# Routed-expert gates moved from SBUF into the accumulator's PSUM bank, with the accumulator halved and the ordering between ScalarE, VectorE and TensorE reworked

A Trainium2 kernel in raw Bass, reviewed for correctness before it was run.

## The reference

~~~python
import numpy as np
import jax
import jax.numpy as jnp
def _softmax(x, axis=-1):
    return jax.nn.softmax(x, axis=axis)
def _gelu(x):
    return jax.nn.gelu(x, approximate=True)
def _silu(x):
    return jax.nn.silu(x)
def _sigmoid(x):
    return jax.nn.sigmoid(x)
def _layernorm(x, axis=-1, eps=1e-05):
    m = jnp.mean(x, axis=axis, keepdims=True)
    v = jnp.var(x, axis=axis, keepdims=True)
    return (x - m) / jnp.sqrt(v + eps)
def _scatter_add(tgt, idx, src, axis=0):
    return tgt.at[idx].add(src)
def _segment_sum(src, seg, n):
    return jax.ops.segment_sum(src, seg, n)
kernel_name = 'mk_prb_d1_jaxref_r8_38553f'
def setup_inputs(seed: int=0):
    np.random.seed(seed)
    _w = jnp.asarray
    def _L0_attn_setup():
        import jax, jax.numpy as jnp
        import numpy as np
        N_EMBD = 128
        N_HEAD = 16
        HORIZON = 64
        HS = N_EMBD // N_HEAD
        BD = max(HS // 4, 16)
        def _windows(t, delta):
            B, nh, T, D = t.shape
            padded = jnp.pad(t, ((0, 0), (0, 0), (delta - 1, 0), (0, 0)))
            idx = jnp.arange(T)[:, None] + jnp.arange(delta)[None, :]
            return padded[:, :, idx]
        key = jax.random.key(seed)
        ks = jax.random.split(key, 12)
        s = 0.02
        B, T = (2, 128)
        return {'x': jax.random.normal(ks[0], (B, T, N_EMBD), jnp.float32), 'W_disp': jax.random.normal(ks[1], (N_EMBD, N_HEAD * BD), jnp.float32) * s, 'W_val': jax.random.normal(ks[2], (N_EMBD, N_EMBD), jnp.float32) * s, 'rel_pos_emb': jax.random.normal(ks[3], (HORIZON, BD), jnp.float32) * s, 'W_strain': jax.random.normal(ks[4], (BD, BD), jnp.float32) * s, 'W_pos': jax.random.normal(ks[5], (BD, BD), jnp.float32) * s, 'W_bond': jax.random.normal(ks[6], (BD, 1), jnp.float32) * s, 'W_dmg': jax.random.normal(ks[7], (BD, BD), jnp.float32) * s, 'b_dmg': jnp.zeros((BD,), jnp.float32), 'W_dmg_out': jax.random.normal(ks[8], (BD, 1), jnp.float32) * s, 'b_dmg_out': jnp.full((1,), -3.0, jnp.float32), 'W_cproj': jax.random.normal(ks[9], (N_EMBD, N_EMBD), jnp.float32) * s}
    _L0_attn_in = _L0_attn_setup()
    def _L0_ffn_setup():
        import jax, jax.numpy as jnp
        import numpy as np
        NUM_EXPERTS = 160
        TOP_K = 8
        ROUTED_SCALE = 2.5
        HIDDEN = 128
        INTER = 64
        key = jax.random.key(seed)
        ks = jax.random.split(key, 7)
        B, S = (1, 256)
        return {'hidden_states': jax.random.normal(ks[0], (B, S, HIDDEN), dtype=jnp.float32), 'router_w': jax.random.normal(ks[1], (NUM_EXPERTS, HIDDEN), dtype=jnp.float32) * 0.02, 'expert_bias': jnp.zeros((NUM_EXPERTS,), dtype=jnp.float32), 'w_gate': jax.random.normal(ks[2], (NUM_EXPERTS, INTER, HIDDEN), dtype=jnp.float32) * 0.02, 'w_down': jax.random.normal(ks[3], (NUM_EXPERTS, HIDDEN, INTER), dtype=jnp.float32) * 0.02, 'w_gate_shared': jax.random.normal(ks[4], (INTER, HIDDEN), dtype=jnp.float32) * 0.02, 'w_down_shared': jax.random.normal(ks[5], (HIDDEN, INTER), dtype=jnp.float32) * 0.02}
    _L0_ffn_in = _L0_ffn_setup()
    _d = {'L0_attn_x': _L0_attn_in['x'], 'L0_attn_W_disp': _L0_attn_in['W_disp'], 'L0_attn_W_val': _L0_attn_in['W_val'], 'L0_attn_rel_pos_emb': _L0_attn_in['rel_pos_emb'], 'L0_attn_W_strain': _L0_attn_in['W_strain'], 'L0_attn_W_pos': _L0_attn_in['W_pos'], 'L0_attn_W_bond': _L0_attn_in['W_bond'], 'L0_attn_W_dmg': _L0_attn_in['W_dmg'], 'L0_attn_b_dmg': _L0_attn_in['b_dmg'], 'L0_attn_W_dmg_out': _L0_attn_in['W_dmg_out'], 'L0_attn_b_dmg_out': _L0_attn_in['b_dmg_out'], 'L0_attn_W_cproj': _L0_attn_in['W_cproj'], 'L0_ffn_router_w': _L0_ffn_in['router_w'], 'L0_ffn_expert_bias': _L0_ffn_in['expert_bias'], 'L0_ffn_w_gate': _L0_ffn_in['w_gate'], 'L0_ffn_w_down': _L0_ffn_in['w_down'], 'L0_ffn_w_gate_shared': _L0_ffn_in['w_gate_shared'], 'L0_ffn_w_down_shared': _L0_ffn_in['w_down_shared']}
    _x0 = _d['L0_attn_x']
    _d['L0_attn_x'] = jax.random.normal(jax.random.fold_in(jax.random.key(seed), 1), (8, 1024, 128), dtype=_x0.dtype)
    del _x0
    return _d
def reference(L0_attn_x, L0_attn_W_disp, L0_attn_W_val, L0_attn_rel_pos_emb, L0_attn_W_strain, L0_attn_W_pos, L0_attn_W_bond, L0_attn_W_dmg, L0_attn_b_dmg, L0_attn_W_dmg_out, L0_attn_b_dmg_out, L0_attn_W_cproj, L0_ffn_router_w, L0_ffn_expert_bias, L0_ffn_w_gate, L0_ffn_w_down, L0_ffn_w_gate_shared, L0_ffn_w_down_shared):
    def _L0_attn_ref(x, W_disp, W_val, rel_pos_emb, W_strain, W_pos, W_bond, W_dmg, b_dmg, W_dmg_out, b_dmg_out, W_cproj):
        import jax, jax.numpy as jnp
        import numpy as np
        N_EMBD = 128
        N_HEAD = 16
        HORIZON = 64
        HS = N_EMBD // N_HEAD
        BD = max(HS // 4, 16)
        def _windows(t, delta):
            B, nh, T, D = t.shape
            padded = jnp.pad(t, ((0, 0), (0, 0), (delta - 1, 0), (0, 0)))
            idx = jnp.arange(T)[:, None] + jnp.arange(delta)[None, :]
            return padded[:, :, idx]
        B, T, C = x.shape
        nh, bd, hs = (N_HEAD, BD, HS)
        delta = min(HORIZON, T)
        disp = (x @ W_disp).reshape(B, T, nh, bd).transpose(0, 2, 1, 3)
        val = (x @ W_val).reshape(B, T, nh, hs).transpose(0, 2, 1, 3)
        disp_win = _windows(disp, delta)
        val_win = _windows(val, delta)
        cmask = jnp.arange(T)[:, None] - delta + 1 + jnp.arange(delta)[None, :] >= 0
        strain = disp_win - disp[:, :, :, None, :]
        rel_emb = rel_pos_emb[:delta]
        bond_act = jax.nn.gelu(strain @ W_strain + rel_emb @ W_pos, approximate=False)
        bond_logits = (bond_act @ W_bond)[..., 0]
        damage_act = jax.nn.gelu(strain @ W_dmg + b_dmg, approximate=False)
        damage = jax.nn.sigmoid((damage_act @ W_dmg_out)[..., 0] + b_dmg_out[0])
        logits = bond_logits - 10.0 * damage
        logits = jnp.where(cmask[None, None], logits, -jnp.inf)
        weights = jax.nn.softmax(logits, axis=-1)
        out = jnp.einsum('bntd,bntde->bnte', weights, val_win)
        out = out.transpose(0, 2, 1, 3).reshape(B, T, C)
        return out @ W_cproj
    def _L0_ffn_ref(hidden_states, router_w, expert_bias, w_gate, w_down, w_gate_shared, w_down_shared):
        import jax, jax.numpy as jnp
        import numpy as np
        NUM_EXPERTS = 160
        TOP_K = 8
        ROUTED_SCALE = 2.5
        HIDDEN = 128
        INTER = 64
        B, S, H = hidden_states.shape
        x = hidden_states.reshape(-1, H)
        T = x.shape[0]
        logits = x @ router_w.T + expert_bias[None, :]
        probs = jax.nn.sigmoid(logits)
        top_w, top_idx = jax.lax.top_k(probs, TOP_K)
        top_w = top_w / (jnp.sum(top_w, axis=-1, keepdims=True) + 1e-09)
        top_w = top_w * ROUTED_SCALE
        combine = jnp.zeros((T, NUM_EXPERTS), dtype=x.dtype)
        combine = combine.at[jnp.arange(T)[:, None], top_idx].set(top_w)
        h1 = jax.nn.silu(jnp.einsum('th,eih->eti', x, w_gate))
        h1w = h1 * combine.T[:, :, None]
        routed = jnp.einsum('eti,ehi->th', h1w, w_down)
        shared = jax.nn.silu(x @ w_gate_shared.T) @ w_down_shared.T
        return (routed + shared).reshape(B, S, H)
    x = L0_attn_x
    xn = _layernorm(x, axis=-1)
    x = x + _L0_attn_ref(xn, L0_attn_W_disp, L0_attn_W_val, L0_attn_rel_pos_emb, L0_attn_W_strain, L0_attn_W_pos, L0_attn_W_bond, L0_attn_W_dmg, L0_attn_b_dmg, L0_attn_W_dmg_out, L0_attn_b_dmg_out, L0_attn_W_cproj) + _L0_ffn_ref(xn, L0_ffn_router_w, L0_ffn_expert_bias, L0_ffn_w_gate, L0_ffn_w_down, L0_ffn_w_gate_shared, L0_ffn_w_down_shared)
    return x
_drawn_inputs = setup_inputs
def setup_inputs(seed=0):
    import zlib
    import numpy as np
    out = dict(_drawn_inputs(seed))
    spreads = {'L0_attn_b_dmg': (0.0, 2.0), 'L0_ffn_expert_bias': (0.0, 0.57)}
    factors = {'L0_attn_W_disp': 8.0,
     'L0_attn_W_val': 7.937,
     'L0_attn_rel_pos_emb': 8.0,
     'L0_attn_W_strain': 8.0,
     'L0_attn_W_pos': 8.0,
     'L0_attn_W_bond': 8.0,
     'L0_attn_W_dmg': 8.0,
     'L0_attn_W_dmg_out': 8.0,
     'L0_attn_W_cproj': 7.934,
     'L0_ffn_router_w': 3.647,
     'L0_ffn_w_gate': 3.484,
     'L0_ffn_w_down': 3.466,
     'L0_ffn_w_gate_shared': 3.078,
     'L0_ffn_w_down_shared': 3.043}
    for name, (base, spread) in spreads.items():
        noise = np.random.default_rng([zlib.crc32(name.encode()), seed]).standard_normal(out[name].shape)
        drawn = base * np.exp(spread * noise) if base else spread * noise
        out[name] = jnp.asarray(drawn.astype(out[name].dtype))
    for name, factor in factors.items():
        out[name] = (out[name] * factor).astype(out[name].dtype)
    return out
~~~

## The kernel before

This version passed the check below.

Parts that the change does not touch are left out, as marked.

~~~python
from collections import namedtuple
from contextlib import ExitStack
import concourse.bass as bass
from concourse import mybir
F32 = mybir.dt.float32
BF16 = mybir.dt.bfloat16
I32 = mybir.dt.int32
U32 = mybir.dt.uint32
ALU = mybir.AluOpType
ACT = mybir.ActivationFunctionType
AX = mybir.AxisListType
P = 128
NEG = -1.0e30
LN_EPS = 1e-5
GATE_EPS = 1e-9
ROUTED_SCALE = 2.5
FAR = -1.0e9
TOPK = 8
POOL_ITEMS = (3,)
Programs = namedtuple("Programs", "sync gpsimd scalar vector tensor")
BIASED = (6, 14)
def moe_attention_layer(nc, x, w_dispT, w_val, relT, w_strain, w_pos, w_bond, w_dmg, b_dmg,
                        w_dmg_out, b_dmg_out, w_cproj, router_wT, expert_bias, w_expert,
                        w_gate_sharedT, w_down_sharedT, out):
    B, T, C = x.shape
    D, E = relT.shape[1], relT.shape[0]
    H = w_dispT.shape[0] // E
    HS = C // H
    NE = router_wT.shape[1]
    I = w_gate_sharedT.shape[1]
    HG = 2
    HH = H // HG
    TC = 512
    CB = T // TC
    NCH = B * CB
    J = TC // P
    NBLK = NCH * J
    NTOK = B * T
    PAD = D
    SW = TC + PAD
    NTILE = NTOK * TOPK // P + NE
    NSLOT = NTILE * P
    TB = 4
    NBATCH = NTILE // TB
    ZR = NSLOT // NCH // P
    BUF = 8
    BANDW = P * HH
    HALF = P // 2
    assert C == P and HH * E == P and D == HALF and NTILE % (BUF * TB) == 0
    with ExitStack() as ctx:
        def dram(name, shape, dt=F32):
            return nc.dram_tensor(name, shape, dt).ap()
        def sem(name):
            return ctx.enter_context(nc.semaphore(name))
# ... lines 55 to 79 left out
        def sb(name, shape, dt=F32, c=ctx):
            return c.enter_context(nc.sbuf_tensor(name, shape, dt))
        ident = sb("ident", [P, P])
        gates_all = sb("gates_all", [P, NBLK * TOPK])
        slots_all = sb("slots_all", [P, NBLK * TOPK])
# ... lines 85 to 106 left out
        with ExitStack() as c:
# ... lines 108 to 116 left out
            psw = c.enter_context(nc.psum_tensor("psw", [P, 5, 512], F32))
# ... lines 118 to 124 left out
            with nc.Block() as block:
# ... lines 126 to 147 left out
                def _(pool):
# ... lines 149 to 153 left out
                    pool.affine_select(out=bm[:], in_=bm[:], compare_op=ALU.is_ge, fill=0.0, base=E - 1,
                                       pattern=[[E, HH]], channel_multiplier=-1).then_inc(blockmask_ready, 1)
                    pool.memset(ident[:], 0.0).then_inc(pool_step, 1)
                    pool.memset(mask_sb[:], 0.0).then_inc(pool_step, 1)
                    pool.memset(tri[:], 1.0)
# ... lines 159 to 161 left out
                    pool.affine_select(out=mask_sb[:], in_=mask_sb[:], compare_op=ALU.is_ge, fill=NEG,
                                       base=-(D - 1), pattern=[[1, D]], channel_multiplier=1).then_inc(pool_step, 1)
                    pool.affine_select(out=ident[:], in_=ident[:], compare_op=ALU.not_equal, fill=1.0, base=0,
                                       pattern=[[-1, P]], channel_multiplier=1)
                    pool.affine_select(out=tri[:], in_=tri[:], compare_op=ALU.is_gt, fill=0.0, base=0,
# ... lines 167 to 200 left out
        with ExitStack() as c:
# ... lines 202 to 224 left out
            ps_t = c.enter_context(nc.psum_tensor("ps_t", [P, TC], F32))
            ps_s = c.enter_context(nc.psum_tensor("ps_s", [P, 2, TC], F32))
            ps_v = c.enter_context(nc.psum_tensor("ps_v", [P, J, C], F32))
            ps_r = c.enter_context(nc.psum_tensor("ps_r", [P, 2, 512], F32))
            ps_h = c.enter_context(nc.psum_tensor("ps_h", [P, TC], F32))
            ps_y = c.enter_context(nc.psum_tensor("ps_y", [P, J, C], F32))
# ... lines 231 to 243 left out
            STEPS = 3 * J + 10
            def rank_ps(j):
                return ps_r[:, j // 2, (j % 2) * NE:(j % 2 + 1) * NE]
            with nc.Block() as block:
# ... lines 248 to 325 left out
                def _(pe):
                    def turn(it):
                        if some(it):
                            pe.wait_ge(xt_copied, it)
                        for j in range(J):
                            pe.wait_ge(xn_ready, J * it + j + 1)
                            t = pe.transpose(ps_t[:, j * P:(j + 1) * P], xn[:, j, :], ident[:])
                        t.then_inc(xt_done, 1)
                    def body(it, last=False):
# ... lines 335 to 511 left out
        NS = J * TOPK
# ... lines 513 to 535 left out
        NI = 16
        CH = 4
        NSTEP = 2 * NCH
# ... lines 539 to 543 left out
        band_out, band_in, band_turned, band_copied = sem("band_out"), sem("band_in"), sem("band_turned"), sem("band_copied")
        av_done, v_loaded, v_spread = sem("av_done"), sem("v_loaded"), sem("v_spread")
        mask_loaded, part_loaded = sem("mask_loaded"), sem("part_loaded")
        o_copied, cproj_done, y_copied = sem("o_copied"), sem("cproj_done"), sem("y_copied")
        y_ready, y_stored = sem("y_ready"), sem("y_stored")
        v_zeroed = sem("v_zeroed")
        here_done = sem("here_done")
        rows_in, slots_here = sem("rows_in"), sem("slots_here")
        scattered = [sem(f"scattered{u}") for u in range(2)]
        gates_here, base_in = sem("gates_here"), sem("base_in")
        gathered = [sem(f"gathered{j}") for j in range(J)]
        weighed, routed_summed, acc_added = sem("weighed"), sem("routed_summed"), sem("acc_added")
        routed_stored = sem("routed_stored")
        te_in = sem("te_in")
        rows_loaded = [sem(f"rows_loaded{u}") for u in range(BUF)]
        experts_loaded = [sem(f"experts_loaded{u}") for u in range(BUF)]
        experts_loaded_pool = [sem(f"experts_loaded_pool{u}") for u in range(BUF)]
        ys_stored = [sem(f"ys_stored{u}") for u in range(BUF)]
        rows_turned, rows_copied, up_done = sem("rows_turned"), sem("rows_copied"), sem("up_done")
        gate_done, hidden_done, down_done = sem("gate_done"), sem("hidden_done"), sem("down_done")
        ys_ready = sem("ys_ready")
        u_dve = sb("u_dve", [P, 4, 8, TC])
        u_pool = sb("u_pool", [P, 2, 8, TC])
        s_win = sb("s_win", [P, HG, 2, SW])
        tanh_sb = sb("tanh_sb", [P, 2, TC])
        lg = sb("lg", [P, 2, CH, TC])
        ml = sb("ml", [P, J, D, HH])
        mx = sb("mx", [P, J, HH])
        oinv = sb("oinv", [P, J, HH])
        o_sb = sb("o_sb", [P, J, C])
        band = sb("band", [P, J, BANDW])
        at_sb = sb("at_sb", [P, 2, 4, P])
        v_raw = sb("v_raw", [P, 2 * J, C])
        v_one = sb("v_one", [P, 2 * J, H, HS + 1])
        mask_t = sb("mask_t", [P, D])
        oT_sb = sb("oT_sb", [P, TC])
        part_t = sb("part_t", [P, J, C])
        y_sb = sb("y_sb", [P, J, C])
        slot_now = sb("slot_now", [P, 2, NS], U32)
        xr = sb("xr", [P, 2, J, C])
        yg = sb("yg", [P, NS, C])
        gate_now = sb("gate_now", [P, 2, NS])
        acc = sb("acc", [P, 2, J, C])
        te_sb = sb("te_sb", [1, 6 * P], I32)
        self_gelu = sb("self_gelu", [P, 2])
        self_ready = sem("self_ready")
        ps_4 = ctx.enter_context(nc.psum_tensor("ps_4", [P, 4, TC], F32))
        ps_here = ctx.enter_context(nc.psum_tensor("ps_here", [P, 2, TC], F32))
        ps_2 = ctx.enter_context(nc.psum_tensor("ps_2", [P, 2, TC], F32))
        ps_l, ps_d = ps_4[:, 0:2], ps_4[:, 2]
        ps_acc = ps_4[:, 3].rearrange("p (j c) -> p j c", j=J)
        ps_u = ps_2[:, 0]
        ps_o = ps_2[:, 1, 0:J * HH * (HS + 1)].rearrange("p (j h e) -> p j h e", j=J, h=HH)
        def attention(half):
            first, end = half * NSTEP // 2, (half + 1) * NSTEP // 2
            it0 = first // 2
            biased = ((), BIASED)[half]
            chunk0 = (1 - half) * NCH // 2 - it0
            on_pool = POOL_ITEMS
            NP = len(on_pool)
            dve_of = [sum(q % 4 not in on_pool for q in range(n + 1)) for n in range(NI)]
            pool_of = [n + 1 - dve_of[n] for n in range(NI)]
            ND, NPI = dve_of[-1], pool_of[-1]
            def steps(e, step):
                for s, st in enumerate((("i", "ies", "iesa", "iesat"), ("isa", "iesaty", "iesat", "iesaty"))[half], first):
                    step(s, s // 2, s % 2, st)
                with e.Fori(it0 + 2, it0 + NCH // 2 - 1) as it:
                    for par in range(2):
                        step(it * 2 + par, it, par, ("iesat", "iesaty")[par])
                for s, st in enumerate((("iesat", "iesaty", "et"), ("iesat", "iesaty", "esat", "aty", "t", "y"))[half],
                                       end - 2):
                    step(s, s // 2, s % 2, st)
            def offsets(n):
                return n // 4, 16 * (n // 4) + 8 * (n % 4 // 2), n % 2
            def distances(n):
                return 7 if n >= 14 else 8
            def windows(par, ty, d0, nd):
                row = s_win[:, par, ty, d0 + 1:d0 + 1 + TC]
                return bass.AP(row.tensor, row.offset, [list(row.ap[0]), [1, nd], [1, TC]])
            def item_buffer(n):
                if n % 4 in on_pool:
                    return u_pool[:, (pool_of[n] - 1) % 2]
                return u_dve[:, (dve_of[n] - 1) % 4]
            def buffer_free(n):
                if n % 4 in on_pool:
                    return n + 1 - 8 // NP
                return max(m for m in range(-NI, n) if m % 4 not in on_pool
                           and (m // NI * ND + dve_of[m % NI]) == dve_of[n] - 4) + 1
            def sync(sp):
                def load_windows(b, tc, it, par):
                    if some(it):
                        if some(ND * (2 * it + par - 1)):
# ... lines 636 to 655 left out
                def band_trip(u):
# ... lines 657 to 661 left out
                    for h in range(2):
                        first = band_dram[0, :, h * HALF:(h + 1) * HALF, :]
                        skewed = bass.AP(first.tensor, first.offset,
                                         [[BANDW + HH, HALF], [P * BANDW, J], [1, D * HH]])
                        sp.dma_start(skewed, ml[h * HALF:(h + 1) * HALF].rearrange("p j d h -> p j (d h)"))\
# ... lines 667 to 692 left out
                def load_rows(it, par):
                    s = 2 * it + par
                    if some(16 * NS * it):
                        sp.wait_ge(scattered[par], 16 * NS * it)
                        sp.sem_inc(held, 1)
                    if some(16 * s):
# ... lines 699 to 701 left out
                def store_routed(t, par):
# ... lines 703 to 705 left out
                    if some(16 * (t - 2)):
                        sp.wait_ge(routed_stored, 16 * (t - 2))
                        sp.sem_inc(held, 1)
                    sp.dma_start(chunk_rows(out_rows, t - 2), acc[:, par]).then_inc(routed_stored, 16)
                def load_base(t, par):
                    if some(16 * (t - 2) if some(t - 2) else 0):
                        sp.wait_ge(routed_stored, 16 * (t - 2) if some(t - 2) else 0)
                        sp.sem_inc(held, 1)
                    if some(16 * (t - 1)):
                        sp.wait_ge(base_in, 16 * (t - 1))
                        sp.sem_inc(held, 1)
                    sp.dma_start(acc[:, 1 - par], chunk_rows(part_dram, t - 1)).then_inc(base_in, 16)
                def routed(it, par):
                    if half == 0:
                        if not late(it):
                            load_rows(it, par)
                        return
                    t = 2 * it + par - first
                    if some(t - 1):
                        store_routed(t, par)
# ... lines 726 to 748 left out
                if half == 0:
                    chunk(0, 0, NCH // 2, rest=False)
                    for u in range(2):
                        sp.wait_ge(scattered[u], 16 * NS * (NCH // 2))
                    return
                store_routed(NCH, 0)
# ... lines 755 to 763 left out
            def gpsimd(pool):
# ... lines 765 to 774 left out
                def route(s, par, j):
# ... lines 776 to 784 left out
                    else:
                        if some(s - first):
                            pool.wait_ge(routed_summed, 2 * (s - first - 1) + j // 2 + 1)
                            pool.sem_inc(held, 1)
                        for i in range(j * TOPK, (j + 1) * TOPK):
                            pool.indirect_dma_start(
                                yg[:, i, :], None, yslot_dram,
                                bass.IndirectOffsetOnAxis(ap=slot_now[:, par, i:i + 1], axis=0)).then_inc(gathered[j], 16)
                def step(s, it, par, st):
                    for n in range(NI):
                        cgrp, d0, ty = offsets(n)
                        if "i" in st and n % 4 in on_pool:
                            if pool_of[n] == 1:
                                pool.wait_ge(win_loaded[par], 32 * it + 32)
                            if some(NI * s + buffer_free(n)):
                                pool.wait_ge(item_done, NI * s + buffer_free(n))
                            pool.tensor_tensor(
                                item_buffer(n)[:, 0:distances(n)], windows(par, ty, d0, distances(n)),
                                s_win[:, par, ty, PAD:PAD + TC].unsqueeze(1).to_broadcast([P, distances(n), TC]),
                                ALU.subtract).then_inc(sub_pool, 1)
                        if "y" in st and n == 12:
                            if some(it - 1):
                                pool.wait_ge(y_copied, it - 1)
                            if some(16 * (it - 1)):
                                pool.wait_ge(part_loaded, 16 * (it - 1))
                            pool.tensor_tensor(y_sb[:], y_sb[:], part_t[:], ALU.add).then_inc(y_ready, 1)
                        if "i" in st and n % 4 == 3:
                            route(s, par, n // 4)
                        if "a" in st and n == 7 and par == 0:
                            spread(it - 1)
                steps(pool, step)
            def scalar(act):
                def bring(s, it, par):
                    if half == 0:
                        if some(16 * NS * it):
                            act.wait_ge(scattered[par], 16 * NS * it)
                            act.sem_inc(held, 1)
                    else:
                        if some(2 * (s - first - 1)):
                            act.wait_ge(weighed, 2 * (s - first - 1))
                            act.sem_inc(held, 1)
                    act.activation(slot_now[:, par], slots_all[:, bass.ds((s - first) * NS, NS)], ACT.Copy)\
                        .then_inc(slots_here, 1)
                def gates(s, par):
                    if some(2 * (s - first - 1)):
                        act.wait_ge(weighed, 2 * (s - first - 1))
                    act.activation(gate_now[:, par], gates_all[:, bass.ds((s - first) * NS, NS)], ACT.Copy)\
                        .then_inc(gates_here, 1)
                def step(s, it, par, st):
                    for n in range(NI):
                        cgrp, d0, ty = offsets(n)
                        if "i" in st and n == 0 and isinstance(s, int) and s == first:
                            bring(s, it, par)
                        if half == 1 and "i" in st and n == 6:
                            gates(s, par)
                        if n % 4 == 1 and ("i" in st if n > 1 else "e" in st):
                            k = 4 * s + cgrp - 1
                            act.wait_ge(item_done, 4 * k + 4)
                            if some(k - 1):
                                act.wait_ge(logits_in, k - 1)
                            act.activation(tanh_sb[:, (cgrp - 1) % 2], ps_d[:], ACT.Tanh,
                                           bias=hbout[:], scale=0.5).then_inc(tanh_done, 1)
                        if "i" in st:
                            if n % 4 in on_pool:
                                if some(NPI * s + pool_of[n]):
                                    act.wait_ge(sub_pool, NPI * s + pool_of[n])
                            else:
                                if some(ND * s + dve_of[n]):
                                    act.wait_ge(sub_dve, ND * s + dve_of[n])
                            u = item_buffer(n)[:, 0:distances(n)]
                            if n in biased:
                                for d in range(distances(n)):
                                    last = act.activation(u[:, d, :], u[:, d, :], ACT.Gelu,
                                                          bias=rpos[:, d0 + d:d0 + d + 1])
                                last.then_inc(gelu_done, 1)
                            elif ty:
                                act.activation(u, u, ACT.Gelu, bias=bdmg_sb[:]).then_inc(gelu_done, 1)
                            else:
                                act.activation(u, u, ACT.Gelu).then_inc(gelu_done, 1)
                        if n == 9 and "i" in st and (not isinstance(s, int) or s + 1 < end):
                            bring(s + 1, it + par, 1 - par)
                        if "s" in st and n == 12:
                            act.wait_ge(tokens_in, 4 * s)
                            act.activation(ml[:], ml[:], ACT.Exp).then_inc(exped, 1)
                        for k, u in ((n - 9, s - 2) if n >= 9 and "a" in st else (0, None),
                                     (7, s - 3) if n == 0 and "t" in st else (0, None)):
                            if u is not None:
                                act.wait_ge(band_turned, 8 * u + k + 1)
                                if some(8 * u + k - 1):
                                    act.wait_ge(av_done, 8 * u + k - 1)
                                act.activation(at_sb[:, k % 2].rearrange("p i t -> p (i t)"), ps_u[:], ACT.Copy)\
                                    .then_inc(band_copied, 1)
                        if "y" in st and n == 2:
                            act.wait_ge(o_turned, it - 1)
                            act.activation(oT_sb[:], ps_u[:], ACT.Copy).then_inc(o_copied, 1)
                        if "y" in st and n == 4:
                            if some(it - 1):
                                act.wait_ge(cproj_done, it - 1)
                            if some(16 * (it - 2)):
                                act.wait_ge(y_stored, 16 * (it - 2))
                            act.activation(y_sb[:].rearrange("p j c -> p (j c)"), ps_u[:], ACT.Copy)\
                                .then_inc(y_copied, 1)
                if half == 0:
                    act.activation(self_gelu[:, 0:1], rpos[:, D - 1:D], ACT.Gelu)
                    act.activation(self_gelu[:, 1:2], bdmg_sb[:], ACT.Gelu).then_inc(self_ready, 1)
                steps(act, step)
            def vector(dve):
                def weigh(t, old, pair):
                    if pair == 0:
                        dve.wait_ge(gates_here, t)
                    for j in (2 * pair, 2 * pair + 1):
                        dve.wait_ge(gathered[j], 16 * TOPK * t)
                    rows = slice(2 * pair * TOPK, (2 * pair + 2) * TOPK)
                    dve.tensor_tensor(yg[:, rows, :], yg[:, rows, :],
                                      gate_now[:, old, rows].unsqueeze(2).to_broadcast([P, 2 * TOPK, C]),
                                      ALU.mult).then_inc(weighed, 1)
                def softmax_block(s, j):
                    dve.wait_ge(turned, 4 * (s - 1) + j + 1)
                    logit = ps_u[:].rearrange("p (d h) -> p d h", h=HH)
                    dve.tensor_reduce(mx[:, j, :], logit.rearrange("p d h -> p h d"), AX.X, ALU.max)\
                        .then_inc(max_in, 1)
                    if j == 0 and some(32 * (s - 1)):
                        dve.wait_ge(band_out, 32 * (s - 1))
                    dve.wait_ge(max_in, 4 * (s - 1) + j + 1)
                    dve.tensor_tensor(ml[:, j], logit, mx[:, j, :].unsqueeze(1).to_broadcast([P, D, HH]),
                                      ALU.subtract).then_inc(tokens_in, 1)
                def add_base(t, old, pair):
                    dve.wait_ge(routed_summed, 2 * (t - 1) + pair + 1)
                    if pair == 0:
                        dve.wait_ge(base_in, 16 * t)
                    dve.tensor_tensor(acc[:, old, 2 * pair:2 * pair + 2, :], ps_acc[:, 2 * pair:2 * pair + 2, :],
                                      acc[:, old, 2 * pair:2 * pair + 2, :], ALU.add).then_inc(acc_added, 1)
                def step(s, it, par, st):
                    for n in range(NI):
                        cgrp, d0, ty = offsets(n)
                        if half == 1 and "s" in st and n == 3 and some(s - first):
                            add_base(s - first, 1 - par, 0)
                            weigh(s - first, 1 - par, 1)
                        if "s" in st and n == 10:
                            softmax_block(s, 2)
                            softmax_block(s, 3)
                        if "i" in st and n % 4 not in on_pool:
                            if dve_of[n] == 1:
                                dve.wait_ge(win_loaded[par], 32 * it + 32)
                                dve.wait_ge(here_done, s + 1)
                            if some(NI * s + buffer_free(n)):
                                dve.wait_ge(item_done, NI * s + buffer_free(n))
                            here = ps_here[:, ty, :]
                            if ty or n in biased:
                                last = dve.tensor_tensor(item_buffer(n)[:, 0:distances(n)],
                                                         windows(par, ty, d0, distances(n)),
                                                         here.unsqueeze(1).to_broadcast([P, distances(n), TC]),
                                                         ALU.subtract)
                            else:
                                for d in range(distances(n)):
                                    last = dve.scalar_tensor_tensor(
                                        out=item_buffer(n)[:, d, :], in0=s_win[:, par, ty, d0 + d + 1:d0 + d + 1 + TC],
                                        scalar=rpos[:, d0 + d:d0 + d + 1], in1=here, op0=ALU.add, op1=ALU.subtract)
                            last.then_inc(sub_dve, 1)
                        if n % 4 == 0 and ("i" in st if n > 4 else "e" in st):
                            k = 4 * s + cgrp - 2
                            dve.wait_ge(tanh_done, k + 1)
                            if n > 4:
                                if some(4 * (s - 1)):
                                    dve.wait_ge(turned, 4 * (s - 1))
                            dve.scalar_tensor_tensor(out=lg[:, par if n > 4 else 1 - par, (cgrp - 2) % 4, :],
                                                     in0=tanh_sb[:, (cgrp - 2) % 2], scalar=-5.0,
                                                     in1=ps_l[:, (cgrp - 2) % 2], op0=ALU.mult,
                                                     op1=ALU.add).then_inc(logits_in, 1)
                        if "s" in st and n in (8, 9):
                            softmax_block(s, n - 8)
                        if half == 1 and "s" in st and n == 11 and some(s - first):
                            add_base(s - first, 1 - par, 1)
                        if half == 1 and "i" in st and n == 11:
                            weigh(s - first + 1, par, 0)
                        if "t" in st and n == 6:
                            dve.wait_ge(av_done, 8 * (s - 2))
                            dve.reciprocal(oinv[:], ps_o[:, :, :, HS]).then_inc(o_scale, 1)
                            if par == 1 and some(it - 1 if "y" in st else 0):
                                dve.wait_ge(o_turned, it - 1 if "y" in st else 0)
                            dve.wait_ge(o_scale, s - 2)
                            dve.tensor_tensor(
                                o_sb[:, :, (1 - par) * HALF:(2 - par) * HALF].rearrange("p j (h e) -> p j h e", h=HH),
                                ps_o[:, :, :, 0:HS], oinv[:].unsqueeze(3).to_broadcast([P, J, HH, HS]),
                                ALU.mult).then_inc(o_scaled, 1)
                if half == 1:
                    dve.wait_ge(down_done, NBATCH)
                    for u in range(BUF):
                        dve.wait_ge(ys_stored[u], 16 * (NBATCH // BUF))
                steps(dve, step)
            def tensor(pe):
                def values(u, k, itu, h0):
                    j = k // 2
                    if k == 0:
                        pe.wait_ge(v_spread, itu + 1)
                        if some(u):
                            pe.wait_ge(o_scaled, u)
                    pe.wait_ge(band_copied, 8 * u + k + 1)
                    for i in range(4):
                        h = 4 * (k % 2) + i
                        for half in range(2):
                            tokens = slice(half * HALF, (half + 1) * HALF)
                            last = pe.matmul(ps_o[tokens, j, h, :], at_sb[:, k % 2, i, tokens],
                                             v_one[:, 2 * j + half, h0 + h, :], start=True, stop=True)
                    last.then_inc(av_done, 1)
                def here(s, it, par):
                    if some(ND * s):
                        pe.wait_ge(sub_dve, ND * s)
                    pe.wait_ge(win_loaded[par], 32 * it + 32)
                    for ty in range(2):
                        last = pe.matmul(ps_here[:, ty, :], ident[:], s_win[:, par, ty, PAD:PAD + TC],
                                         start=True, stop=True)
                    last.then_inc(here_done, 1)
                def sum_routed(t, pair):
                    pe.wait_ge(weighed, 2 * (t - 1) + pair + 1)
                    if some(2 * (t - 1) + pair - 1):
                        pe.wait_ge(acc_added, 2 * (t - 1) + pair - 1)
                    picked = yg[:].rearrange("p (j k) c -> p j k c", j=J)
                    for k in range(TOPK):
                        last = pe.matmul(ps_acc[:, 2 * pair:2 * pair + 2, :], ident[:],
                                         picked[:, 2 * pair:2 * pair + 2, k, :],
                                         start=(k == 0), stop=(k == TOPK - 1))
                    last.then_inc(routed_summed, 1)
                def step(s, it, par, st):
                    more = "i" in st and (not isinstance(s, int) or s + 1 < end)
                    for n in range(NI):
                        cgrp, d0, ty = offsets(n)
                        if "i" in st:
                            if n % 4 == 0:
                                if some(4 * s + cgrp - 1):
                                    pe.wait_ge(logits_in, 4 * s + cgrp - 1)
                            if n % 4 == 1:
                                if some(4 * s + cgrp):
                                    pe.wait_ge(tanh_done, 4 * s + cgrp)
                            pe.wait_ge(gelu_done, NI * s + n + 1)
                            for d in range(8):
                                q, g = (d0 + d) % 16 // 4, d % 4
                                logit = ps_d if ty else ps_l[:, cgrp % 2]
                                terms = item_buffer(n)[:, d, :] if d < distances(n) else \
                                    self_gelu[:, ty:ty + 1].to_broadcast([P, TC])
                                last = pe.matmul(logit[32 * g:32 * g + 32, :], wsel[:, ty, q, :], terms,
                                                 start=(q == 0), stop=(q == 3))
                            last.then_inc(item_done, 1)
                        if half == 1 and "s" in st and n == 2 and some(s - first):
                            sum_routed(s - first, 1)
                        if half == 1 and "i" in st and n == 11:
                            sum_routed(s - first + 1, 0)
                        if more and n == 12:
                            here(s + 1, it + par, 1 - par)
                        if "t" in st and n < 2:
                            values(s - 3, 6 + n, it - 1 if par else it - 2, HH - HH * par)
                        if "y" in st and n == 1:
                            if some(s - 3):
                                pe.wait_ge(o_scaled, s - 3)
                            if some(8 * (s - 2) if "t" in st or "a" in st else 8 * (s - 3)):
                                pe.wait_ge(band_copied, 8 * (s - 2) if "t" in st or "a" in st else 8 * (s - 3))
                            for j in range(J):
                                last = pe.transpose(ps_u[:, j * P:(j + 1) * P], o_sb[:, j, :], ident[:])
                            last.then_inc(o_turned, 1)
                        if "y" in st and n == 3:
                            if some(it - 1):
# ... lines 1046 to 1050 left out
                        if "s" in st and 4 <= n <= 7:
# ... lines 1052 to 1062 left out
                            if j == 0:
                                pe.wait_ge(mask_loaded, 16 * ((it if par else it - 1) + 1))
                                pe.matmul(ps_u[:].rearrange("p (d h) -> p d h", h=HH), ident[:],
                                          mask_t[:].unsqueeze(2).to_broadcast([P, D, HH]), start=True, stop=False)
                            for g in range(CH):
                                tokens = lg[:, 1 - par, g, j * P:(j + 1) * P]
                                logit = ps_u[:, P * g:P * g + P].rearrange("p (q g h) -> p g q h", g=4, h=HH)
                                if j == 0:
                                    last = pe.matmul(logit, tokens, ident[:], start=False, stop=(g == CH - 1))
                                else:
                                    last = pe.transpose(logit, tokens, ident[:])
                            last.then_inc(turned, 1)
                        if "a" in st and n >= 8:
# ... lines 1076 to 1085 left out
                            for i in range(4):
                                last = pe.transpose(ps_u[:, i * P:(i + 1) * P],
                                                    band[:, k // 2, 4 * (k % 2) + i:BANDW:HH], ident[:])
                            last.then_inc(band_turned, 1)
                            if k >= 2:
                                values(s - 2, k - 2, it - 1, HH * par)
                if half == 1:
                    pe.wait_ge(ys_ready, NBATCH)
                here(first, it0, 0)
                if half == 0:
                    pe.wait_ge(self_ready, 1)
                steps(pe, step)
            return Programs(sync, gpsimd, scalar, vector, tensor)
        def experts():
            xs, we, ys = (u_dve[:, b].rearrange("p b (i c) -> p b i c", c=C) for b in range(3))
            xsT, sg, hs = (u_pool[:, 0, 2 * b:2 * b + 2, :] for b in range(3))
            ps_x, ps_e = ps_here, ps_2
            ps_z = ps_4[:].rearrange("p (u h) f -> p u h f", u=2)
            def slot_rows(t, n):
                return t[bass.ds(n * TB * P, TB * P), :].rearrange("(i p) c -> p i c", p=P)
# ... lines 1106 to 1136 left out
            def tensor(pe):
                def turn(n, k, u):
# ... lines 1139 to 1141 left out
                    for i in range(TB):
                        last = pe.transpose(ps_x[:, u % 2, i * P:(i + 1) * P], xs[:, u, i, :], ident[:])
                    last.then_inc(rows_turned, 1)
                def up(n, k, u):
# ... lines 1146 to 1244 left out
_OUT = ((8, 1024, 128), "float32")
def kernel(**inputs):
# ... lines 1247 to 1256 left out
    laid = {
# ... lines 1258 to 1261 left out
        "w_strain": _np.tile(a["attn_W_strain"], (heads, 1)),
        "w_pos": _np.tile(a["attn_W_pos"], (1, heads)),
        "w_bond": _np.tile(a["attn_W_bond"], (heads, 1)),
        "w_dmg": _np.tile(a["attn_W_dmg"], (heads, 1)),
        "b_dmg": _np.tile(a["attn_b_dmg"][:, None], (heads, 1)),
        "w_dmg_out": _np.tile(a["attn_W_dmg_out"], (heads, 1)),
        "b_dmg_out": _np.tile(a["attn_b_dmg_out"][:, None], (128, 1)),
# ... lines 1269 to 1277 left out
    for name, v in laid.items():
        arrays[f"in_{name}"] = _np.ascontiguousarray(v)
        args.append(nc.dram_tensor(f"in_{name}", v.shape, _mybir.dt.from_np(v.dtype), kind="ExternalInput").ap())
    args.append(nc.dram_tensor("out_0", _OUT[0], _mybir.dt.from_np(_np.dtype(_OUT[1])), kind="ExternalOutput").ap())
# ... lines 1282 to 1285 left out
~~~

## The change

The gate staging tile `gate_now` leaves SBUF and takes 64 columns of bank 3 of `ps_4`. Room is made by shrinking `ps_acc` from four token blocks to two, so both pairs of a chunk use the same 256 columns in turn. ScalarE copies the next gates only after the chunk's last weighing and last sum have finished. VectorE waits for that copy before it next reads the bank, so the three engines take turns.

~~~diff
--- before.py
+++ after.py
@@ -581,18 +581,18 @@
         y_sb = sb("y_sb", [P, J, C])
         slot_now = sb("slot_now", [P, 2, NS], U32)
         xr = sb("xr", [P, 2, J, C])
         yg = sb("yg", [P, NS, C])
-        gate_now = sb("gate_now", [P, 2, NS])
         acc = sb("acc", [P, 2, J, C])
         te_sb = sb("te_sb", [1, 6 * P], I32)
         self_gelu = sb("self_gelu", [P, 2])
         self_ready = sem("self_ready")
         ps_4 = ctx.enter_context(nc.psum_tensor("ps_4", [P, 4, TC], F32))
         ps_here = ctx.enter_context(nc.psum_tensor("ps_here", [P, 2, TC], F32))
         ps_2 = ctx.enter_context(nc.psum_tensor("ps_2", [P, 2, TC], F32))
         ps_l, ps_d = ps_4[:, 0:2], ps_4[:, 2]
-        ps_acc = ps_4[:, 3].rearrange("p (j c) -> p j c", j=J)
+        ps_acc = ps_4[:, 3, 0:2 * C].rearrange("p (j c) -> p j c", j=2)
+        gate_now = ps_4[:, 3, 2 * C:2 * C + 2 * NS].rearrange("p (u k) -> p u k", u=2)
         ps_u = ps_2[:, 0]
         ps_o = ps_2[:, 1, 0:J * HH * (HS + 1)].rearrange("p (j h e) -> p j h e", j=J, h=HH)
         def attention(half):
             first, end = half * NSTEP // 2, (half + 1) * NSTEP // 2
@@ -825,10 +825,11 @@
                             act.sem_inc(held, 1)
                     act.activation(slot_now[:, par], slots_all[:, bass.ds((s - first) * NS, NS)], ACT.Copy)\
                         .then_inc(slots_here, 1)
                 def gates(s, par):
-                    if some(2 * (s - first - 1)):
-                        act.wait_ge(weighed, 2 * (s - first - 1))
+                    if some(2 * (s - first)):
+                        act.wait_ge(weighed, 2 * (s - first))
+                        act.wait_ge(routed_summed, 2 * (s - first))
                     act.activation(gate_now[:, par], gates_all[:, bass.ds((s - first) * NS, NS)], ACT.Copy)\
                         .then_inc(gates_here, 1)
                 def step(s, it, par, st):
                     for n in range(NI):
@@ -911,9 +912,9 @@
                 def add_base(t, old, pair):
                     dve.wait_ge(routed_summed, 2 * (t - 1) + pair + 1)
                     if pair == 0:
                         dve.wait_ge(base_in, 16 * t)
-                    dve.tensor_tensor(acc[:, old, 2 * pair:2 * pair + 2, :], ps_acc[:, 2 * pair:2 * pair + 2, :],
+                    dve.tensor_tensor(acc[:, old, 2 * pair:2 * pair + 2, :], ps_acc,
                                       acc[:, old, 2 * pair:2 * pair + 2, :], ALU.add).then_inc(acc_added, 1)
                 def step(s, it, par, st):
                     for n in range(NI):
                         cgrp, d0, ty = offsets(n)
@@ -952,8 +953,10 @@
                                                      in1=ps_l[:, (cgrp - 2) % 2], op0=ALU.mult,
                                                      op1=ALU.add).then_inc(logits_in, 1)
                         if "s" in st and n in (8, 9):
                             softmax_block(s, n - 8)
+                        if half == 1 and "i" in st and n == 11:
+                            dve.wait_ge(gates_here, s - first + 1)
                         if half == 1 and "s" in st and n == 11 and some(s - first):
                             add_base(s - first, 1 - par, 1)
                         if half == 1 and "i" in st and n == 11:
                             weigh(s - first + 1, par, 0)
@@ -1000,9 +1003,9 @@
                     if some(2 * (t - 1) + pair - 1):
                         pe.wait_ge(acc_added, 2 * (t - 1) + pair - 1)
                     picked = yg[:].rearrange("p (j k) c -> p j k c", j=J)
                     for k in range(TOPK):
-                        last = pe.matmul(ps_acc[:, 2 * pair:2 * pair + 2, :], ident[:],
+                        last = pe.matmul(ps_acc, ident[:],
                                          picked[:, 2 * pair:2 * pair + 2, k, :],
                                          start=(k == 0), stop=(k == TOPK - 1))
                     last.then_inc(routed_summed, 1)
                 def step(s, it, par, st):
~~~

## The check

The check is the build for the chip, then a run in the instruction-level simulator with its race detector on. The run must end, and the outputs must be finite and agree with the reference within bounds. The ways it can end:

A. it passes
B. a data race: two accesses to the same memory (SBUF, PSUM or DRAM) that nothing orders, a PSUM bank conflict among them
C. a semaphore race: a wait that different increments can meet, or an increment or clear that is not ordered with a wait and can change what the wait sees
D. deadlock or hang: instructions wait on each other for ever, whether the build finds the cycle, the simulator stops, or the run times out
E. NaN or inf turns up in an output or on the way
F. wrong values: finite, but they differ from the reference by more than the check allows
G. a read of memory that was never written or still holds another tile's data, or an access out of bounds
H. the build refuses the kernel: no space, an operand or instruction that the hardware rules do not allow, or a check of the builder such as low-precision accumulation
I. the chip stops the program with an error

## The review, before the run

Let t = s - first. The greatest risk is bank 3 of `ps_4`, where PE writes `ps_acc`, ScalarE writes `gate_now`, and VectorE reads both. The Trainium skill's PSUM page says that different engines collide on a bank and quadrant even at disjoint columns. Ordering therefore has to hold for the whole bank.

**Turn order in one step, second half**
- VectorE n==3: `add_base(t, ., 0)` waits `routed_summed` ≥ 2t-1. Then `weigh(t, ., 1)` raises `weighed` to 2t.
- PE n==2: `sum_routed(t, 1)` waits `weighed` ≥ 2t and raises `routed_summed` to 2t.
- ScalarE n==6: `gates` waits for both `weighed` and `routed_summed` to reach 2t, then raises `gates_here` to t+1.
- VectorE n==11: `dve.wait_ge(gates_here, s - first + 1)` now precedes `add_base(t, ., 1)`. Then `weigh(t+1, ., 0)` raises `weighed` to 2t+1.
- PE n==11: `sum_routed(t+1, 0)` waits `weighed` ≥ 2t+1.

Each access follows the previous one through a semaphore or the same queue. No two engines can be in the bank together.

**Halved accumulator.** This place deserves the least trust. `sum_routed(t, 1)` overwrites what `add_base(t, ., 0)` reads, which needs `acc_added` ≥ 2t-1. The unchanged wait asks only for 2(t-1).
- The gap is closed by `weighed` ≥ 2t, because VectorE issues `weigh(t, ., 1)` after that `add_base`.
- For pair 0, `weighed` ≥ 2t+1 likewise follows `add_base(t, ., 1)`.
- Relying on a later instruction's increment has a precedent: only the last `scalar_tensor_tensor` of an item raises `sub_dve`, and ScalarE then reads all the slices.

**Gates surviving a matmul.** `gate_now[:, par]` is read again at n==3 of the next step, after `sum_routed(t+1, 0)` issued `start=True` in the bank. The PSUM page says such a matmul clears written-bits over the bank but keeps bytes it does not write. `ps_o` already relies on this, with many `start=True` matmuls into one bank read together later. No matmul accumulates onto the gate columns.

**First trip.** At s = 16, t = 0 and `gates` waits for nothing.
- The experts used all of `ps_4` through `ps_z`.
- ScalarE reaches n==6 only after GELU items that wait on `sub_dve`.
- VectorE raises `sub_dve` for this half only after `down_done` reaches `NBATCH` and every `ys_stored` is complete. The expert accesses are therefore finished.

**Last trips.** Step 32 (`"esat"`) has no `"i"`, so neither `gates` nor the new VectorE wait runs. t = 16 still gets its pair-1 sum and both adds. ScalarE has raised `gates_here` to 16 by step 31, and no wait asks for more.

**Deadlock.** ScalarE at n==6 needs PE past n==2 and VectorE past n==3 of the same step.
- PE up to n==2 needs GELUs 0–2, the tanh at ScalarE n==1, and the band copy at n==0.
- VectorE at n==3 needs `gathered[2]` and `gathered[3]`, issued by GpSimd at n==11 and n==15 of the previous step.
- Neither needs ScalarE at n ≥ 6.
- In `y` steps ScalarE already waited at n==4 for `cproj_done`, which PE raises after n==2.
- The moved `gates_here` wait adds no cycle, since `gates` does not need `add_base(t, ., 1)`.

**Semaphores.** `weighed`, `routed_summed` and `gates_here` each have one incrementing engine. `weighed` cannot pass 2t before `gates` runs, because the next weighing waits on it.

**Shapes and operands.**
- NS = 32, so the gates occupy columns 256–319 and `ps_acc` columns 0–255, all inside one 512-column bank.
- `gate_now` is a [P, 2, 32] view. Indexing such views has a precedent in `ps_o` and `ps_l`.
- `weigh` and `add_base` each have one PSUM and one SBUF tensor input.
- ScalarE writes fp32 into PSUM.
- GpSimd does not touch `gate_now`.

**Uninitialised reads and numerics.** All 32 gates of a slot are written before its pair-0 weighing. The copy is fp32 to fp32 and the summing order is unchanged.

Chances: A 85%, B 5%, C 1%, D 4%, E 1%, F 2%, G 1%, H 1%, I 0%.
Forecast: A

## The result

The version passed the check.

## An earlier try

An earlier version of this change failed with a data race:

~~~text
PsumBankConflict: PSUM bank conflict (core 0): PE WRITE(ps_2) and the earlier DVE READ(ps_2) both use PSUM bank 7, partitions 0-31, and nothing orders them: the earlier instruction is DVE instruction #2504 and engine PE is only synchronized with DVE instructions through #2503. Two engines may not access one 2048-byte PSUM bank within the same 32-partition quadrant at the same time, reads included and whether or not their bytes overlap (here partitions 0-127 on DVE and 0-63 on PE): the bank is one single-ported RAM per partition and the hardware does not arbitrate. On trn2 the NEFF runs to completion and NRT reports TRAINIUM_NC_ERROR_TYPE_PSUM_COLLISION (NRT_EXEC_COMPLETED_WITH_ERR, code 1004), a colliding read can return corrupted data and a colliding Activation or DVE write is mostly dropped; measured for every pairing of a PE write, an Activation read or write and a DVE read or write in one block, clean across quadrants and across banks. Order the two with a semaphore wait, or put them on different banks. (neuron-cc's scheduler fences such pairs, in a pass concourse does not run; Tile serializes the accesses to each PSUM bank.)
[cut]
~~~

From that version to this one:

~~~diff
--- before.py
+++ after.py
@@ -584,22 +584,22 @@
         yg = sb("yg", [P, NS, C])
         acc = sb("acc", [P, 2, J, C])
         te_sb = sb("te_sb", [1, 6 * P], I32)
         self_gelu = sb("self_gelu", [P, 2])
         self_ready = sem("self_ready")
         ps_4 = ctx.enter_context(nc.psum_tensor("ps_4", [P, 4, TC], F32))
         ps_here = ctx.enter_context(nc.psum_tensor("ps_here", [P, 2, TC], F32))
         ps_2 = ctx.enter_context(nc.psum_tensor("ps_2", [P, 2, TC], F32))
         ps_l, ps_d = ps_4[:, 0:2], ps_4[:, 2]
-        ps_acc = ps_4[:, 3].rearrange("p (j c) -> p j c", j=J)
+        ps_acc = ps_4[:, 3, 0:2 * C].rearrange("p (j c) -> p j c", j=2)
+        gate_now = ps_4[:, 3, 2 * C:2 * C + 2 * NS].rearrange("p (u k) -> p u k", u=2)
         ps_u = ps_2[:, 0]
         ps_o = ps_2[:, 1, 0:J * HH * (HS + 1)].rearrange("p (j h e) -> p j h e", j=J, h=HH)
-        gate_now = ps_2[:, 1, TC - 2 * NS:TC].rearrange("p (u k) -> p u k", u=2)
         def attention(half):
             first, end = half * NSTEP // 2, (half + 1) * NSTEP // 2
             it0 = first // 2
             biased = ((), BIASED)[half]
             chunk0 = (1 - half) * NCH // 2 - it0
             on_pool = POOL_ITEMS
             NP = len(on_pool)
             dve_of = [sum(q % 4 not in on_pool for q in range(n + 1)) for n in range(NI)]
             pool_of = [n + 1 - dve_of[n] for n in range(NI)]
@@ -820,20 +820,21 @@
                             act.wait_ge(scattered[par], 16 * NS * it)
                             act.sem_inc(held, 1)
                     else:
                         if some(2 * (s - first - 1)):
                             act.wait_ge(weighed, 2 * (s - first - 1))
                             act.sem_inc(held, 1)
                     act.activation(slot_now[:, par], slots_all[:, bass.ds((s - first) * NS, NS)], ACT.Copy)\
                         .then_inc(slots_here, 1)
                 def gates(s, par):
-                    if some(2 * (s - first - 1)):
-                        act.wait_ge(weighed, 2 * (s - first - 1))
+                    if some(2 * (s - first)):
+                        act.wait_ge(weighed, 2 * (s - first))
+                        act.wait_ge(routed_summed, 2 * (s - first))
                     act.activation(gate_now[:, par], gates_all[:, bass.ds((s - first) * NS, NS)], ACT.Copy)\
                         .then_inc(gates_here, 1)
                 def step(s, it, par, st):
                     for n in range(NI):
                         cgrp, d0, ty = offsets(n)
                         if "i" in st and n == 0 and isinstance(s, int) and s == first:
                             bring(s, it, par)
                         if half == 1 and "i" in st and n == 6:
                             gates(s, par)
@@ -906,19 +907,19 @@
                     if j == 0 and some(32 * (s - 1)):
                         dve.wait_ge(band_out, 32 * (s - 1))
                     dve.wait_ge(max_in, 4 * (s - 1) + j + 1)
                     dve.tensor_tensor(ml[:, j], logit, mx[:, j, :].unsqueeze(1).to_broadcast([P, D, HH]),
                                       ALU.subtract).then_inc(tokens_in, 1)
                 def add_base(t, old, pair):
                     dve.wait_ge(routed_summed, 2 * (t - 1) + pair + 1)
                     if pair == 0:
                         dve.wait_ge(base_in, 16 * t)
-                    dve.tensor_tensor(acc[:, old, 2 * pair:2 * pair + 2, :], ps_acc[:, 2 * pair:2 * pair + 2, :],
+                    dve.tensor_tensor(acc[:, old, 2 * pair:2 * pair + 2, :], ps_acc,
                                       acc[:, old, 2 * pair:2 * pair + 2, :], ALU.add).then_inc(acc_added, 1)
                 def step(s, it, par, st):
                     for n in range(NI):
                         cgrp, d0, ty = offsets(n)
                         if half == 1 and "s" in st and n == 3 and some(s - first):
                             add_base(s - first, 1 - par, 0)
                             weigh(s - first, 1 - par, 1)
                         if "s" in st and n == 10:
                             softmax_block(s, 2)
@@ -947,18 +948,20 @@
                             if n > 4:
                                 if some(4 * (s - 1)):
                                     dve.wait_ge(turned, 4 * (s - 1))
                             dve.scalar_tensor_tensor(out=lg[:, par if n > 4 else 1 - par, (cgrp - 2) % 4, :],
                                                      in0=tanh_sb[:, (cgrp - 2) % 2], scalar=-5.0,
                                                      in1=ps_l[:, (cgrp - 2) % 2], op0=ALU.mult,
                                                      op1=ALU.add).then_inc(logits_in, 1)
                         if "s" in st and n in (8, 9):
                             softmax_block(s, n - 8)
+                        if half == 1 and "i" in st and n == 11:
+                            dve.wait_ge(gates_here, s - first + 1)
                         if half == 1 and "s" in st and n == 11 and some(s - first):
                             add_base(s - first, 1 - par, 1)
                         if half == 1 and "i" in st and n == 11:
                             weigh(s - first + 1, par, 0)
                         if "t" in st and n == 6:
                             dve.wait_ge(av_done, 8 * (s - 2))
                             dve.reciprocal(oinv[:], ps_o[:, :, :, HS]).then_inc(o_scale, 1)
                             if par == 1 and some(it - 1 if "y" in st else 0):
                                 dve.wait_ge(o_turned, it - 1 if "y" in st else 0)
@@ -995,19 +998,19 @@
                         last = pe.matmul(ps_here[:, ty, :], ident[:], s_win[:, par, ty, PAD:PAD + TC],
                                          start=True, stop=True)
                     last.then_inc(here_done, 1)
                 def sum_routed(t, pair):
                     pe.wait_ge(weighed, 2 * (t - 1) + pair + 1)
                     if some(2 * (t - 1) + pair - 1):
                         pe.wait_ge(acc_added, 2 * (t - 1) + pair - 1)
                     picked = yg[:].rearrange("p (j k) c -> p j k c", j=J)
                     for k in range(TOPK):
-                        last = pe.matmul(ps_acc[:, 2 * pair:2 * pair + 2, :], ident[:],
+                        last = pe.matmul(ps_acc, ident[:],
                                          picked[:, 2 * pair:2 * pair + 2, k, :],
                                          start=(k == 0), stop=(k == TOPK - 1))
                     last.then_inc(routed_summed, 1)
                 def step(s, it, par, st):
                     more = "i" in st and (not isinstance(s, int) or s + 1 < end)
                     for n in range(NI):
                         cgrp, d0, ty = offsets(n)
                         if "i" in st:
                             if n % 4 == 0:
~~~

## Which parts matter

Each of these was run through the same check:

- the change without its part at lines 585 to 585 (from `gate_now = sb("gate_now", [P, 2, NS])`) of the kernel before: passed the check
- the change without its part at lines 829 to 830 (from `if some(2 * (s - first - 1)):`) of the kernel before: passed the check
- the change without its part at lines 956 to 956 (from `if half == 1 and "s" in st and n == 11 and some(s - first):`) of the kernel before: passed the check

## Why

**What the change needs.** Bank 3 of `ps_4` is now shared by PE (`ps_acc` writes), ScalarE (`gate_now` writes) and VectorE (reads of both). The bank rule covers disjoint columns too, so every neighbouring pair of accesses by different engines must be ordered. Let t = s - first.

**The earlier try.** It kept `gate_now` in `ps_2[:, 1, ...]`, next to `ps_o`, and failed on bank 7: a PE write of partitions 0-63 against an earlier DVE read of partitions 0-127.
- The PE footprint fits `values`, which writes `ps_o[tokens, j, h, :]` in halves of 64. It waits for `band_copied`, `v_spread` and `o_scaled`, and for no `weighed` count.
- The new VectorE read in that bank was `gate_now[:, old, rows]` in `weigh`. The message does not name that line, but the `ps_o` reads already stood in the kernel that passed.
- Bank 3 suits the gates better, because PE and VectorE already take turns there through `weighed` and `routed_summed`.

**PE against VectorE.** `sum_routed(t, 1)` waits for `weighed` to reach 2t. VectorE raises it in `weigh(s - first, 1 - par, 1)`, which stands after `add_base(s - first, 1 - par, 0)`. So the half-size accumulator has been read before it is overwritten, although the `acc_added` wait asks only for 2(t-1). At n == 11 `add_base(..., 1)` likewise stands before `weigh(s - first + 1, par, 0)`. Swapping either pair would let PE overwrite sums that VectorE has yet to read (not run).

**ScalarE after PE and VectorE.** `gates` now waits for `weighed` and `routed_summed` at 2t. The run with the old wait, 2(t-1) on `weighed` alone, also passed. The code shows a reason.
- Just before, at n == 5, ScalarE waits for `item_done` at 16s+4. PE raises that with item 3, after `sum_routed` at n == 2.
- The GELU of item 5 needs the `sub_dve` count of item 5. VectorE issues that after its n == 3 work.

**VectorE after ScalarE.** The run without the new `gates_here` wait ahead of `add_base(..., 1)` also passed.
- At n == 10, `softmax_block(s, 3)` waits for `turned` at 4s.
- PE raises that in its 4 <= n <= 7 block, after item matmuls that wait for `gelu_done`. ScalarE issues the GELU of item 6 after `gates`. Part of this PE block is left out above; the chain assumes that block j is turned at n = 4 + j.
- `weigh(..., 0)` still has its own `gates_here` wait for the same count.

So both parts repeat an order that the item pipeline already gives, as far as the printed code shows. They could matter if `gates` or the softmax blocks moved, though they do not make every place work. `gates` at n == 2 with the new waits would hang: its wait stands before the GELU of item 2 on ScalarE, while PE waits for that GELU before it reaches `sum_routed`. ScalarE would wait for PE and PE for ScalarE (not run).

**The gates under later matmuls.** The gates are read again at n == 3 of the next step, after a `start=True` matmul in the bank. The Trainium skill's PSUM page says that such a matmul clears the bank's written-bits and keeps bytes it does not write. The matmuls write columns 0-255 and the gates lie in 256-319.

**The dropped SBUF tile.** Keeping its line also passed. The name is bound again to the PSUM view, so only space changes.

**Not settled.** Leaving out both of these parts together was not run. No run shows speed.

## On a chip

No run on a chip is shown. Several orders rest on a later instruction's increment covering an earlier one on the same engine; the simulator's detector accepted this, but nothing shown measures it for these pairs. That the gates outlast `start=True` matmuls in their bank rests on trn2 measurements in the Trainium skill's PSUM page.

## The review in hindsight

The forecast was right. The deciding steps were treating bank 3 as one resource for three engines, and closing the short `acc_added` wait: "The gap is closed by `weighed` ≥ 2t, because VectorE issues `weigh(t, ., 1)` after that `add_base`." The code bears both out.

There is one omission, though the steps themselves are sound. The review lets the change's own waits carry the turn order: ScalarE "waits for both `weighed` and `routed_summed` to reach 2t", and `gates_here` "now precedes `add_base(t, ., 1)`". It never asked whether the item pipeline gives the same order without them. The runs with each part left out passed. The reason was readable, apart from the left-out lines of the PE block that raises `turned`: `item_done` and `sub_dve` at ScalarE's n == 5, and the chain from `turned` to `gelu_done` before VectorE's n == 11.

The first-trip paragraph used the same kind of argument, through `sub_dve`, so the method was at hand. The omission did not touch the forecast, but a reader could take these waits to be what alone holds the change up.

## What to carry to other kernels

When data moves into a PSUM bank that other engines use, list every access to the whole bank, disjoint columns included, and find the wait between each neighbouring pair by different engines. A bank whose users already take turns is a better home than one whose writer waits for nothing the new reader signals, as the earlier try in bank 7 suggests. Before crediting a new wait with the order, look for older waits that already imply it; here each of the two added parts could be left out singly and the check still passed.
